# A change to a kernel

A Trainium2 kernel in raw Bass. Each change is traced through the code before it is run; then its result is given, and at the end why.

## The inputs

From the reference program:

~~~python
kernel_name = 'mk_decoder_postln_d1_seqx_r8_675d49'
~~~

The reference program's inputs, by name, type and shape:

~~~text
x: float32 [4, 256, 256]
itok_BxS_13_99985: int32 [4, 256]
ctx_2048: float32 [4, 256, 256]
L0_attn_q_proj: float32 [256, 256]
L0_attn_k_proj: float32 [256, 256]
L0_attn_v_proj: float32 [256, 256]
L0_attn_o_proj: float32 [256, 256]
L0_ffn_Wr: float32 [256, 4]
L0_ffn_br: float32 [4]
L0_ffn_Wg: float32 [4, 256, 1024]
L0_ffn_Wu: float32 [4, 256, 1024]
L0_ffn_Wd: float32 [4, 1024, 256]
~~~

## The kernel

This version passes the check below. Parts that the changes do not touch are left out, as marked.

~~~python
from contextlib import ExitStack
import numpy as np
import concourse.bass as bass
import concourse.mybir as mybir
F32, F16, BF16, I32 = mybir.dt.float32, mybir.dt.float16, mybir.dt.bfloat16, mybir.dt.int32
ALU, ACT, AX = mybir.AluOpType, mybir.ActivationFunctionType, mybir.AxisListType
P = 128
B, S, D = 4, 256, 256
H, DK = 16, 16
E, F = 4, 1024
T = B * S
NT = T // P
TB = S // P
NK = D // P
NF = F // P
NS = NT + E - 1
G = 4
# ... lines 18 to 21 left out
SLOT = 64
ROW = D + 2
VOCAB_PART = 12500 // E
W_SCALE = 256.0
EPS = 1e-5
# ... lines 27 to 34 stand in the diff
NR3 = (E - 1) * T + NS * P
CH = 1024
NCTX = E * NK * D // CH
EW = 2 * NK * F + NF * D
NCH = NCTX + E * EW // CH
RING = 4
# ... lines 41 to 46 stand in the diff
    with ctx:
        def sb(name, shape, dt):
            return ctx.enter_context(nc.sbuf_tensor(name, shape, dt))
        def sem(name):
            return ctx.enter_context(nc.semaphore(name))
        wf_hi = sb("wf_hi", [P, E * EW], F16)
# ... lines 53 to 58 left out
        identF = sb("identF", [P, P], F32)
        identH = sb("identH", [P, P], F16)
        identB = sb("identB", [P, P], BF16)
        before = sb("before", [P, P], F16)
        ones = sb("ones", [P, P], F16)
        maskS = sb("maskS", [P, G, P], BF16)
# ... lines 65 to 81 stand in the diff
        base_e = sb("base_e", [P, E], F32)
        where = sb("where", [P, NS, E], F32)
        pos = sb("pos", [P, NS], F32)
        pos_i = sb("pos_i", [P, NS], I32)
        tile_ge = sb("tile_ge", [P, NS, E - 1], F32)
        tile_e = sb("tile_e", [P, NS], F32)
        tile_i = sb("tile_i", [P, 2, NS], I32)
        wr_sb = sb("wr_sb", [P, NK, E], F32)
        br_sb = sb("br_sb", [P, E], F32)
        lg = sb("lg", [P, NS, E], F32)
        ex = sb("ex", [P, NS, E], F32)
        ohf = sb("ohf", [P, NS, E], F32)
        top = sb("top", [P, NS], F32)
        valid = sb("valid", [P, NS], F32)
        off = sb("off", [P, NS], F32)
# ... lines 97 to 107 left out
        def carve(shape, dt):
            n = int(np.prod(shape))
            size = n * (4 if dt in (F32, I32) else 2)
            a = arena[:, at[0] // 4:(at[0] + size) // 4]
            at[0] += size
            assert at[0] <= ARENA, at[0]
            if dt != F32:
                a = a.bitcast(dt)
            names = "abcd"[:len(shape)]
            return a.rearrange(f"p ({' '.join(names)}) -> p {' '.join(names)}", **dict(zip(names, shape)))
# ... lines 118 to 141 left out
        XS = carve([NS, ROW], F32)
        X2 = carve([NS, ROW], F32)
        a_hi = [carve([NK, P], F16) for _ in range(2)]
        a_lo = [carve([NK, P], F16) for _ in range(2)]
        sg = carve([F], F32)
        hh = carve([F], F32)
# ... lines 148 to 154 stand in the diff
        ps = ctx.enter_context(nc.psum_tensor("ps", [P, 8, 512], F32))
        def ps16(k, rows=slice(0, P)):
            return ps[rows, k, :].bitcast(F16)
        sorted2 = nc.dram_tensor("sorted2", [NS * P, ROW], F32, kind="Internal").ap()
        sorted3 = nc.dram_tensor("sorted3", [NR3, ROW], F32, kind="Internal").ap()
        in_ids, in_wo, in_xtok, in_r = (sem(n) for n in ("in_ids", "in_wo", "in_xtok", "in_r"))
        in_wqkv = [sem(f"in_wqkv{k}") for k in range(NK)]
        in_xT = [sem(f"in_xT{b}") for b in range(B)]
        in_ch = [sem(f"in_ch{r}") for r in range(RING)]
        in_late = [sem(f"in_late{r}") for r in range(LATE)]
        const_z, const_r, const_s, const_m, const_q2, fillrow = (sem(n) for n in (
            "const_z", "const_r", "const_s", "const_m", "const_q2", "fillrow"))
        filled = sem("filled")
        w_hi, w_lo, x_hi, x_lo, c_hi, c_lo = (sem(n) for n in ("w_hi", "w_lo", "x_hi", "x_lo", "c_hi", "c_lo"))
        proj_qk, proj_v, qkv_hi, qkv_lo = (sem(n) for n in ("proj_qk", "proj_v", "qkv_hi", "qkv_lo"))
        kT_rdy, qT_rdy, kT_done, q_even, q_odd = (sem(n) for n in ("kT_rdy", "qT_rdy", "kT_done", "q_even", "q_odd"))
        s_rdy, maxed, m_neg, mT_rdy, mT_done, m_row = (sem(n) for n in (
            "s_rdy", "maxed", "m_neg", "mT_rdy", "mT_done", "m_row"))
        st_rdy, exped, p_lo, av_rdy, o_read, o_norm = (sem(n) for n in (
            "st_rdy", "exped", "p_lo", "av_rdy", "o_read", "o_norm"))
# ... lines 175 to 194 stand in the diff
            return (1, 7, 4, 6)[tt] if tt < 2 * TB else 7
        bank_kT, bank_qT = bank_qk, bank_v
        def bank_mT(b):
# ... lines 198 to 207 left out
        def chunk_src(c):
            return ring[:, (c % RING) * CH:(c % RING + 1) * CH]
        xT_st = ring[:, 0:NK * T].rearrange("p (k t) -> p k t", k=NK)
        wqkv_st = ring[:, NK * T:NK * (T + 3 * D)].rearrange("p (k n) -> p k n", k=NK)
        wo_st = ring[:, NK * (T + 3 * D):NK * (T + 4 * D)].rearrange("p (k n) -> p k n", k=NK)
        xTv_hi = xT_hi[:, :].rearrange("p (k t) -> p k t", k=NK)
# ... lines 214 to 221 stand in the diff
            r = n % RING
            return ring[:, r * CH:(r + 1) * CH], in_ch[r], 16 * (n // RING + 1)
        block = ctx.enter_context(nc.Block())
        @block.sync
        def _(sp):
            sp.dma_start(ids_sb[:, :], ids).then_inc(in_ids, 16)
            sp.dma_start(xT_st[:, :, 0:S], xT[:, :, 0:S]).then_inc(in_xT[0], 16)
            for k in range(NK):
                sp.dma_start(wqkv_st[:, k], wqkvT[:, k]).then_inc(in_wqkv[k], 16)
            for b in range(1, B):
                sp.dma_start(xT_st[:, :, b * S:(b + 1) * S], xT[:, :, b * S:(b + 1) * S]).then_inc(in_xT[b], 16)
            sp.dma_start(wo_st, woT).then_inc(in_wo, 16)
# ... lines 234 to 240 left out
            def load(n):
# ... lines 242 to 253 left out
                dst, arrived, _ = staged(n)
                sp.dma_start(dst, src).then_inc(arrived, 16)
            def max_rows(b):
                sp.wait_ge(mT_done, b + 1)
                for par in range(2):
                    row = par * SLOT + 3 * DK
# ... lines 260 to 273 left out
            sp.wait_ge(scat2, 16 * NT)
            for i in range(NS):
                sp.dma_start(XS[:, i, :], sorted2[i * P:(i + 1) * P, :]).then_inc(ld2[i], 16)
            while n < NCH:
                load(n)
                n += 1
            sp.wait_ge(row_rdy, 1)
            for i in range(NS):
# ... lines 282 to 288 stand in the diff
            links = [0]
            def link(ins):
                links[0] += 1
                ins.then_inc(link_g, 1)
                pool.wait_ge(link_g, links[0])
            g.iota(tiles[:, :], pattern=[[1, NS]], base=0, channel_multiplier=0,
# ... lines 295 to 301 stand in the diff
            g.memset(reset_e[:, :, :], 1.0)
            g.memset(ones[:, :].bitcast(F32), float(np.array([0x3C003C00], np.uint32).view(np.float32)[0]))
            g.memset(identH[:, :].bitcast(F32), 0.0)
# ... lines 305 to 310 stand in the diff
                g.memset(Qs[j][:, :, 3, :], 0.0)
                g.memset(Ks[j][:, :, 3, :], 0.0)
            link(g.affine_select(out=identH[:, :], in_=identH[:, :], compare_op=ALU.not_equal, fill=1.0,
                                 base=0, pattern=[[-1, P]], channel_multiplier=1))
# ... lines 315 to 320 left out
            g.affine_select(out=identB[:, :], in_=identB[:, :], compare_op=ALU.not_equal, fill=1.0,
                            base=0, pattern=[[-1, P]], channel_multiplier=1)
            g.affine_select(out=maskS[:, :, :], in_=maskS[:, :, :], compare_op=ALU.is_ge, fill=NEG,
                            base=0, pattern=[[0, G], [-1, P]], channel_multiplier=1).then_inc(const_m, 1)
            g.memset(identF[:, :], 0.0)
            link(g.memset(maskT[:, :, :].bitcast(F32), 0.0))
            g.affine_select(out=identF[:, :], in_=identF[:, :], compare_op=ALU.not_equal, fill=1.0,
                            base=0, pattern=[[-1, P]], channel_multiplier=1)
            g.affine_select(out=maskT[:, :, :], in_=maskT[:, :, :], compare_op=ALU.is_ge, fill=NEG,
                            base=0, pattern=[[0, G], [1, P]], channel_multiplier=-1).then_inc(const_m, 1)
# ... lines 331 to 343 left out
            def scatter2(b):
                for j in range(TB):
                    tt = TB * b + j
                    pool.wait_ge(x1_rdy, tt + 1)
                    g.indirect_dma_start(sorted2[:, :], bass.IndirectOffsetOnAxis(ap=pos_i[:, tt:tt + 1], axis=0),
                                         X1[:, tt, :], None, bounds_check=NS * P - 1,
                                         oob_is_err=False).then_inc(scat2, 16)
            for n in range(STEPS):
# ... lines 352 to 359 left out
                g.tensor_tensor(Pl[n % 2][:, c], Pf[:, c], Ph[n % 2][:, c], ALU.subtract).then_inc(p_lo, 1)
                if n >= 3 * NG + 1 and n - 3 * NG - 1 < B - 2:
                    if n == 3 * NG + 1:
                        pool.wait_ge(filled, 32)
                        pool.wait_ge(pos_rdy, 1)
                    scatter2(n - 3 * NG - 1)
            pool.wait_ge(mv1, NT - TB)
            inv_std(mv[:, :, 1], TB, rs1)
            scatter2(B - 2)
            pool.wait_ge(mv1, NT)
# ... lines 370 to 386 stand in the diff
                pool.wait_ge(ve3, i + 1)
                g.tensor_tensor(rstd[:, p:p + 1], veps[:, p:p + 1], minus_half[:, 0:1], ALU.pow).then_inc(rs3, 1)
                pool.wait_ge(f3, i + 1)
                g.indirect_dma_start(out, bass.IndirectOffsetOnAxis(ap=out_i[:, p:p + 1], axis=0),
                                     fin[p], None, bounds_check=T - 1,
                                     oob_is_err=False).then_inc(scat_out[p], 16)
# ... lines 393 to 397 left out
        def _(act):
# ... lines 399 to 483 left out
            def exps_router(part):
                first, last = PARTS[part]
# ... lines 486 to 490 left out
            for s in range(NS + 6):
# ... lines 492 to 501 left out
                if 0 <= i < NS:
# ... lines 503 to 505 left out
                    a.activation(sg[:, 0:D], ps[:, 2, 0:D], ACT.Silu, scale=1 / W_SCALE).then_inc(sg2, 1)
                i = s - 2
                if 0 <= i < NS:
# ... lines 509 to 511 left out
                    a.activation(h_hi[:, 0:NK], ps[:, 3, 0:D].rearrange("p (k t) -> p k t", k=NK),
                                 ACT.Copy).then_inc(h2hi, 1)
                i = s - 5
                if 0 <= i < NS:
                    act.wait_ge(x2T_rdy, i + 1)
                    if i >= 1:
# ... lines 518 to 531 stand in the diff
                    act.wait_ge(gu_b, i - 1)
                a.activation(a_hi[p], ps[:, 6, 0:D].rearrange("p (k t) -> p k t", k=NK), ACT.Copy).then_inc(a3hi, 1)
            def silu(i, half):
                act.wait_ge((gu_a, gu_b)[half], i + 1)
                if not (isinstance(i, int) and i < 1):
                    act.wait_ge(h3, 2 * i + half - 1)
                a.activation(sg[:, half * 512:(half + 1) * 512], ps[:, 2 * half, :], ACT.Silu,
                             scale=1 / W_SCALE).then_inc(sg3, 1)
            def h_hi3(i):
                act.wait_ge(h3T, i + 1)
                if not (isinstance(i, int) and i < 1):
                    act.wait_ge(y3, i)
# ... lines 544 to 551 stand in the diff
                if not last:
                    x_hi3(i + 1, 1 - p)
                silu(i, 1)
# ... lines 555 to 561 stand in the diff
            tile(NS - 1, (NS - 1) % 2, last=True)
            act.wait_ge(y3, NS - 1)
            for c in range(2):
                act.wait_ge(endT, c + 1)
                a.activation(h_hi[:, 4 * c:4 * c + 4], ps[:, 4 + c, :].rearrange("p (k t) -> p k t", t=P),
                             ACT.Copy).then_inc(end_hi, 1)
        @block.vector
        def _(dve):
            v = nc.vector
            links = [0]
            def link(ins):
                links[0] += 1
                ins.then_inc(link_v, 1)
                dve.wait_ge(link_v, links[0])
            def split_lo(n):
                dve.wait_ge(c_hi, n + 1)
# ... lines 578 to 585 stand in the diff
                link(v.tensor_tensor(tile_ge[:, :, :], tiles[:, :].unsqueeze(2).to_broadcast([P, NS, E - 1]),
                                     end_e[:, 0:E - 1].unsqueeze(1).to_broadcast([P, NS, E - 1]), ALU.is_ge))
                link(v.reduce_sum(tile_e[:, :], tile_ge[:, :, :], AX.X))
                v.tensor_copy(tile_i[:, which, :], tile_e[:, :]).then_inc(tile_rdy, 1)
            def running():
                link(v.tensor_tensor_scan(run[:, :, :].rearrange("p e i -> p (e i)"),
                                          reset[:, :, :].rearrange("p e i -> p (e i)"),
                                          cnt[:, :, :].rearrange("p e i -> p (e i)"), 0.0, ALU.mult, ALU.add))
            def counts():
                dve.wait_ge(cnt_rdy, 1)
                v.tensor_copy(cum[:, 0:NT, :], ps[:, 7, 0:NT * E].rearrange("p (i e) -> p i e", e=E))
                v.tensor_copy(cnt[:, :, 0:NT], ps[:, 7, 256:256 + NT * E].rearrange("p (i e) -> p e i", e=E)
                              ).then_inc(cnt_sb, 1)
            def slots():
                link(v.tensor_tensor(base_e[:, :], end_e[:, :], nt_e[:, :], ALU.subtract))
                link(v.tensor_tensor(run[:, :, 0:NT], run[:, :, 0:NT], cnt[:, :, 0:NT], ALU.subtract))
                link(v.scalar_tensor_tensor(out=run[:, :, 0:NT], in0=base_e[:, :].unsqueeze(2).to_broadcast([P, E, NT]),
                                            scalar=float(P), in1=run[:, :, 0:NT], op0=ALU.mult, op1=ALU.add))
                link(v.tensor_tensor(where[:, 0:NT, :], cum[:, 0:NT, :],
                                     run[:, :, 0:NT].rearrange("p e i -> p i e"), ALU.add))
# ... lines 606 to 658 stand in the diff
                                     jump[:, 0:E - 1].unsqueeze(1).to_broadcast([P, NS, E - 1]), ALU.mult))
                link(v.reduce_sum(tile_row[:, :], tile_ge[:, :, :], AX.X))
                v.tensor_tensor(row_i[:, :], tile_row[:, :], steps[:, :], ALU.add).then_inc(row_rdy, 1)
# ... lines 662 to 667 left out
            v.tensor_tensor(oh[:, 0:NT, :].rearrange("p i e -> p e i"), ge[:, 0:E, :], ge[:, 1:E + 1, :],
                            ALU.subtract).then_inc(oh_rdy, 1)
# ... lines 670 to 705 left out
            def maxima(b, g):
                n = NG * b + g
                dst = Mx[:, :, :, 2 * g:2 * g + 2].rearrange("p t r a -> p t a r")
# ... lines 709 to 730 left out
            def outputs(b, g):
# ... lines 732 to 742 left out
                dst = On[:, :, g * G * DK:(g + 1) * G * DK]
                for q in range(TB):
                    ins = v.tensor_tensor(dst[:, q].rearrange("p (a c) -> p a c", c=DK), Oa[:, q * G:(q + 1) * G, :],
# ... lines 746 to 800 left out
            for step in range(STEPS):
# ... lines 802 to 825 left out
                if 1 <= step < STEPS - 1 and n < ATT_CHUNKS:
                    split_lo(n)
                    n += 1
                if projected_at(step) is not None:
                    proj_lo(projected_at(step))
# ... lines 831 to 837 stand in the diff
            stats1(B - 2)
            norm1(B - 2)
            o_lo(B - 1)
            split_lo(n)
# ... lines 842 to 844 left out
            norm1(B - 1)
            while n < NCH - LAST:
                split_lo(n)
# ... lines 848 to 860 stand in the diff
                                    a_hi[s % 2], ALU.subtract).then_inc(a2lo, 1)
                j = s - 3
                if 0 <= j < NS:
# ... lines 864 to 866 left out
                    v.scalar_tensor_tensor(out=res[j % 2], in0=ps[:, (4, 7)[j % 2], 0:D], scalar=inv,
                                           in1=XS[:, j, 0:D], op0=ALU.mult, op1=ALU.add).then_inc(r2, 1)
# ... lines 869 to 879 left out
                if 0 <= i < NS:
                    dve.wait_ge(h2hi, i + 1)
                    v.tensor_tensor(h_lo[:, 0:NK], ps[:, 3, 0:D].rearrange("p (k t) -> p k t", k=NK),
                                    h_hi[:, 0:NK], ALU.subtract).then_inc(h2lo, 1)
                if 0 <= j < NS:
                    dve.wait_ge(bn2, j + 1)
                    v.bn_aggr(mv[:, j % 2, :], st[:, j % 2, :]).then_inc(mv2, 1)
                i = s - 4
                if 0 <= i < NS:
# ... lines 889 to 904 stand in the diff
                                a_hi[p], ALU.subtract).then_inc(a3lo, 1)
            def gated(i, half):
                dve.wait_ge(sg3, 2 * i + half + 1)
                if not (isinstance(i, int) and i < 1):
                    dve.wait_ge(h3T, i)
                v.scalar_tensor_tensor(out=hh[:, half * 512:(half + 1) * 512], in0=ps[:, 2 * half + 1, :], scalar=inv,
                                       in1=sg[:, half * 512:(half + 1) * 512],
                                       op0=ALU.mult, op1=ALU.mult).then_inc(h3, 1)
            def h_lo3(i):
                dve.wait_ge(h3hi, i + 1)
                v.tensor_tensor(h_lo, ps[:, 4:6, :].rearrange("p c (k t) -> p (c k) t", t=P), h_hi,
                                ALU.subtract).then_inc(h3lo, 1)
            def statistics(i, p, scattered):
                row = XS[:, bass.ds(i, 1), :].rearrange("p o d -> p (o d)")
                dve.wait_ge(y3, i + 1)
                if scattered is not None:
                    dve.wait_ge(scat_out[p], 16 * scattered)
                v.scalar_tensor_tensor(out=res[p], in0=ps[:, 7, 0:D], scalar=row[:, D + 1:D + 2],
                                       in1=row[:, 0:D], op0=ALU.mult, op1=ALU.add).then_inc(r3, 1)
                dve.wait_ge(r3, i + 1)
                v.bn_stats(st[:, p, :], res[p]).then_inc(bn3, 1)
                dve.wait_ge(bn3, i + 1)
                v.tensor_copy(out_i[:, p:p + 1], row[:, D:D + 1])
                v.bn_aggr(mv[:, p, :], st[:, p, :]).then_inc(mv3, 1)
            def finish(i, p):
                dve.wait_ge(rs3, i + 1)
# ... lines 931 to 950 stand in the diff
            tile(NS - 1, 0, last=True, scattered=(NS - 2) // 2)
            for c in range(2):
                dve.wait_ge(end_hi, c + 1)
                v.tensor_tensor(h_lo[:, 4 * c:4 * c + 4], ps[:, 4 + c, :].rearrange("p (k t) -> p k t", t=P),
                                h_hi[:, 4 * c:4 * c + 4], ALU.subtract).then_inc(end_lo, 1)
# ... lines 956 to 959 left out
        def _(pe):
            t = nc.tensor
            def count(bank, first, last):
                n = (last - first) * E
# ... lines 964 to 969 stand in the diff
                        last = t.matmul(dst, xs(k), ws(k), start=(k == 0 and m == 0), stop=(k == nk - 1 and m == 2))
                return last
            def keep_warm(n, moving, bank=6):
                for _ in range(n):
                    t.matmul(ps[:, bank, 0:moving.shape[-1]], ones[:, :], moving, start=True, stop=True)
            pe.wait_ge(const_r, 1)
            pe.wait_ge(oh_rdy, 1)
# ... lines 977 to 1060 left out
            def values(b, g):
# ... lines 1062 to 1070 left out
                for i in range(G):
                    h = G * g + i
                    for qt, parts in ((0, ((0, 0),)), (1, ((1, 0), (2, 1)))):
                        dst = ps[:, 6, (qt * G + i) * w:(qt * G + i + 1) * w]
# ... lines 1075 to 1156 left out
            experts = [pe.value_load(tile_i[0:1, 0, i:i + 1], min_val=0, max_val=E - 1) for i in range(NS)]
# ... lines 1158 to 1160 left out
            for s in range(NS + 7):
# ... lines 1162 to 1169 left out
                if 0 <= i < NS:
                    if i == 0:
                        pe.wait_ge(c_lo, CTX_AT + NCTX)
                    expert = experts[i]
# ... lines 1174 to 1188 left out
                if 0 <= i < NS:
                    expert = experts[i]
# ... lines 1191 to 1205 left out
                if 0 <= i < NS:
                    if i == 0:
                        pe.wait_ge(in_r, 32)
# ... lines 1209 to 1237 stand in the diff
                    at_ = lambda k, n=n: expert * EW + (n * NK + k) * F + half * 512
                    last = three(ps[:, 2 * half + n, :], lambda k: a_hi[p][:, k], lambda k: a_lo[p][:, k],
                                 lambda k: wf_hi[:, bass.ds(at_(k), 512)],
                                 lambda k: wf_lo[:, bass.ds(at_(k), 512)], NK)
# ... lines 1242 to 1248 stand in the diff
                                       identF[:, :])
# ... lines 1250 to 1290 stand in the diff
                last = t.transpose(ps[:, 4 + k // 4, (k % 4) * P:(k % 4 + 1) * P], hh[:, k * P:(k + 1) * P],
                                   identF[:, :])
                if k % 4 == 3:
                    last.then_inc(endT, 1)
            pe.wait_ge(a3lo, NS)
            keep_warm(WARM_END, wf_hi[:, 0:512])
            pe.wait_ge(mv3, NS - 1)
# ... lines 1298 to 1304 left out
def kernel(x, itok_BxS_13_99985, ctx_2048, L0_attn_q_proj, L0_attn_k_proj, L0_attn_v_proj, L0_attn_o_proj,
# ... lines 1306 to 1315 left out
    wf = [np.concatenate([chunked(np.asarray(w)[e]).reshape(P, -1) for w in (L0_ffn_Wg, L0_ffn_Wu, L0_ffn_Wd)],
                         axis=1) for e in range(E)]
# ... lines 1318 to 1336 left out
~~~

## The check

Each version is built for the chip and then run in the instruction-level simulator with its race detector on. The run must end, and the outputs must be finite and agree with the reference within bounds. A version can fail by a data race, a semaphore race, a deadlock, NaN or inf, wrong values, a read of memory that it has not written, or a refusal by the build. The simulator fills memory that was never written with NaN and refuses most reads of bytes that still belong to an earlier tile. The race detector takes semaphore waits and drains, with what follows from them, as order. Queue order serves between TensorE's matmuls and transposes, except in the row-tile case below; on another engine it does not order a compute instruction's write after an earlier compute instruction's read, whatever the distance. It also counts as data races, when nothing orders them, two engines on one PSUM bank and 32-partition quadrant, reads included; two matmuls from different row tiles of one tiling mode into one bank and quadrant; and two Pool instructions in which different Q7 cores both read or both write the same 16 partitions, the cores being counted from each operand's start partition. A wait on an engine's compute instruction covers its earlier compute instructions. Most reads of SBUF or PSUM bytes last written under another tensor's name are refused, padding included.

## Change 1, to the kernel above

~~~diff
--- before.py
+++ after.py
@@ -27,8 +27,9 @@
 NEG = -3.0e38
 PAD_TOKEN = 4096.0
 NOWHERE = 8192.0
-PARTS = ((0, 7), (7, NS))
-PART_BANK = (6, 1)
+PARTS = ((0, 4), (4, 8), (8, 10), (10, NS))
+PART_BANK = (6, 1, 6, 1)
+WIDE = max(b - a for a, b in PARTS) + 1
 PEEL = 4
 LOOPS = (NS - 1 - PEEL) // 2
 assert PEEL + 2 * LOOPS + 1 == NS
@@ -41,6 +42,8 @@
 LATE = 7
 LAST = 5
 WARM_START, WARM_GAP, WARM_END = 30, 8, 5
+WARM_SCATTER, WARM_LOAD = 10, 6
+SCATTER_LAG = PARTS[0][1] + 3
 DOWN = 2 * NK * F
 def build(nc, x_tok, xT, ids, wqkvT, woT, ctxT, Wr, br, Wf, out):
     ctx = ExitStack()
@@ -65,17 +68,18 @@
         maskT = sb("maskT", [P, G, P], BF16)
         fill = sb("fill", [P, ROW], F32)
         steps = sb("steps", [P, NS], F32)
-        region = sb("region", [P, E], F32)
         tiles = sb("tiles", [P, NS], F32)
-        reset = sb("reset", [P, E, NS], F32)
+        reset = sb("reset", [P, E, NT], F32)
         reset_e = sb("reset_e", [P, NS, E], F32)
-        cum = sb("cum", [P, NS, E], F32)
+        region_h = sb("region_h", [P, WIDE, E], F16)
+        oh_sum = sb("oh_sum", [P, len(PARTS), E], F16)
+        cum = sb("cum", [P, NT, E], F32)
         minus_half = sb("minus_half", [P, NS], F32)
         ids_sb = sb("ids_sb", [P, NT], I32)
         ge = sb("ge", [P, E + 1, NT], F32)
         oh = sb("oh", [P, NS, E], F16)
-        cnt = sb("cnt", [P, E, NS], F32)
-        run = sb("run", [P, E, NS], F32)
+        cnt = sb("cnt", [P, E, NT], F32)
+        run = sb("run", [P, E, NT], F32)
         over = sb("over", [P, E, NT], F32)
         nt_e = sb("nt_e", [P, E], F32)
         end_e = sb("end_e", [P, E], F32)
@@ -148,7 +152,6 @@
         h_hi = carve([NF, P], F16)
         h_lo = carve([NF, P], F16)
         x2T = carve([NK, P], F32)
-        xrow = carve([D], F32)
         res = [carve([D], F32) for _ in range(2)]
         fin = [carve([D], F32) for _ in range(2)]
         late = [carve([CH], F32) for _ in range(LATE)]
@@ -175,20 +178,21 @@
         oT_rdy, oT_hi, oT_lo, wo_rdy, res1, bn1, mv1, rs1, x1_rdy = (sem(n) for n in (
             "oT_rdy", "oT_hi", "oT_lo", "wo_rdy", "res1", "bn1", "mv1", "rs1", "x1_rdy"))
         link_v, link_g = sem("link_v"), sem("link_g")
-        oh_rdy, cnt_rdy, cnt_sb, pos_rdy, tile_rdy = (sem(n) for n in ("oh_rdy", "cnt_rdy", "cnt_sb", "pos_rdy", "tile_rdy"))
+        oh_rdy, sum_rdy, cnt_rdy, cnt_sb, pos_rdy, tile_rdy = (sem(n) for n in (
+            "oh_rdy", "sum_rdy", "cnt_rdy", "cnt_sb", "pos_rdy", "tile_rdy"))
         scat2, scat3 = sem("scat2"), sem("scat3")
         scat_out = [sem(f"scat_out{i}") for i in range(2)]
         ld2 = [sem(f"ld2_{i}") for i in range(NS)]
-        ld3 = [sem(f"ld3_{i}") for i in range(PEEL + 2)]
+        ld3 = [sem(f"ld3_{i}") for i in range(NS)]
         a2T, a2hi, a2lo, z_rdy, sg2, h2, h2T, h2hi, h2lo, y2, r2, bn2, mv2, rs2, x2_rdy, x2T_rdy, x2T_sb, lg_rdy = (
             sem(n) for n in ("a2T", "a2hi", "a2lo", "z_rdy", "sg2", "h2", "h2T", "h2hi", "h2lo", "y2", "r2", "bn2", "mv2",
                              "rs2", "x2_rdy", "x2T_rdy", "x2T_sb", "lg_rdy"))
-        lg_sb, ex_rdy, w_rdy, row_rdy = (sem(n) for n in ("lg_sb", "ex_rdy", "w_rdy", "row_rdy"))
+        lg_sb, ex_rdy, w_rdy, row_rdy, valid_rdy = (sem(n) for n in ("lg_sb", "ex_rdy", "w_rdy", "row_rdy", "valid_rdy"))
         p_lo_last = sem("p_lo_last")
         endT, end_hi, end_lo = sem("endT"), sem("end_hi"), sem("end_lo")
-        a3T, a3hi, a3lo, gu_a, gu_b, sg3, h3, h3T, h3hi, h3lo, y3, r3, bn3, mv3, ve3, xrow_rdy, rs3, f3 = (
+        a3T, a3hi, a3lo, gu_a, gu_b, sg3, h3, h3T, h3hi, h3lo, y3, r3, bn3, mv3, ve3, rs3, f3 = (
             sem(n) for n in ("a3T", "a3hi", "a3lo", "gu_a", "gu_b", "sg3", "h3", "h3T", "h3hi", "h3lo", "y3",
-                             "r3", "bn3", "mv3", "ve3", "xrow_rdy", "rs3", "f3"))
+                             "r3", "bn3", "mv3", "ve3", "rs3", "f3"))
         def bank_qk(tt):
             return (0, 2, 3, 5)[tt] if tt < 2 * TB else 0
         def bank_v(tt):
@@ -214,8 +218,14 @@
         xTv_lo = xT_lo[:, :].rearrange("p (k t) -> p k t", k=NK)
         ATT_CHUNKS = NCH - LATE - RING
         CTX_AT = 8
-        ORDER = list(range(NCTX, NCH))
-        ORDER = ORDER[:CTX_AT] + list(range(NCTX)) + ORDER[CTX_AT:]
+        per = EW // CH
+        gate_up_of = [[NCTX + e * per + c for c in range(DOWN // CH)] for e in range(E)]
+        down_of = [[NCTX + e * per + c for c in range(DOWN // CH, per)] for e in range(E)]
+        ORDER = (gate_up_of[0] + gate_up_of[1] + list(range(NCTX)) + gate_up_of[2] + down_of[0] + gate_up_of[3] +
+                 down_of[1] + down_of[2] + down_of[3])
+        assert ORDER.index(NCTX - 1) == CTX_AT + NCTX - 1
+        assert min(ORDER.index(c) for c in gate_up_of[3] + down_of[3]) >= ATT_CHUNKS
+        assert all(ORDER.index(c) < NCH - LAST for e in range(E) for c in gate_up_of[e])
         def staged(n):
             if n >= NCH - LATE:
                 return late[n - (NCH - LATE)], in_late[n - (NCH - LATE)], 16
@@ -282,7 +292,7 @@
                 row = sp.value_load(row_i[0:1, i:i + 1], min_val=0, max_val=NR3 - P)
                 if i == 0:
                     sp.wait_ge(scat3, 16 * NS)
-                sp.dma_start(XS[:, i, :], sorted3[bass.ds(row, P), :]).then_inc(ld3[min(i, PEEL + 1)], 16)
+                sp.dma_start(XS[:, i, :], sorted3[bass.ds(row, P), :]).then_inc(ld3[i], 16)
         @block.gpsimd
         def _(pool):
             g = nc.gpsimd
@@ -295,7 +305,7 @@
                    allow_small_or_imprecise_dtypes=True)
             g.iota(steps[:, :], pattern=[[P, NS]], base=0, channel_multiplier=0,
                    allow_small_or_imprecise_dtypes=True)
-            g.iota(region[:, :], pattern=[[T, E]], base=0, channel_multiplier=0,
+            g.iota(region_h[:, :, :], pattern=[[0, WIDE], [T // P, E]], base=0, channel_multiplier=0,
                    allow_small_or_imprecise_dtypes=True)
             g.memset(cnt[:, :, :], 0.0)
             g.memset(reset[:, :, :], 1.0)
@@ -305,6 +315,7 @@
             link(g.memset(before[:, :].bitcast(F32), 0.0))
             g.memset(reset[:, :, 0:1], 0.0)
             g.memset(reset_e[:, :, 0:1], 0.0)
+            g.memset(region_h[:, WIDE - 1, :], 0.0)
             g.affine_select(out=before[:, :], in_=before[:, :], compare_op=ALU.is_ge, fill=1.0,
                             base=0, pattern=[[-1, P]], channel_multiplier=1).then_inc(const_r, 1)
             for j in range(2):
@@ -370,17 +381,28 @@
             inv_std(mv[:, :, 1], TB, rs1)
             scatter2(B - 1)
             for i in range(NS):
+                pool.wait_ge(ld2[i], 16)
+            g.tensor_scalar(valid[:, :], XS[:, :, D], float(T), None, ALU.is_lt).then_inc(valid_rdy, 1)
+            g.tensor_copy(X2[:, :, D:D + 1], XS[:, :, D:D + 1]).then_inc(valid_rdy, 1)
+            pool.wait_ge(valid_rdy, 1)
+            g.tensor_scalar(off[:, :], valid[:, :], -NOWHERE, NOWHERE, ALU.mult, ALU.add).then_inc(valid_rdy, 1)
+            pool.wait_ge(valid_rdy, 3)
+            def scatter3(i):
+                part = sum(i >= b for _, b in PARTS)
+                pool.wait_ge(pos_rdy, part + 2)
+                pool.wait_ge(w_rdy, part + 1)
+                g.indirect_dma_start(sorted3[:, :], bass.IndirectOffsetOnAxis(ap=pos_i[:, i:i + 1], axis=0),
+                                     X2[:, i, :], None, bounds_check=NR3 - 1,
+                                     oob_is_err=False).then_inc(scat3, 16)
+            for i in range(NS):
                 pool.wait_ge(mv2, i + 1)
                 link(g.tensor_scalar(veps[:, i % 2:i % 2 + 1], mv[:, i % 2, 1:2], EPS, None, ALU.add))
                 g.tensor_tensor(rstd[:, i % 2:i % 2 + 1], veps[:, i % 2:i % 2 + 1], minus_half[:, 0:1],
                                 ALU.pow).then_inc(rs2, 1)
-            for part, (first, last) in enumerate(PARTS):
-                pool.wait_ge(pos_rdy, part + 2)
-                pool.wait_ge(w_rdy, part + 1)
-                for i in range(first, last):
-                    g.indirect_dma_start(sorted3[:, :], bass.IndirectOffsetOnAxis(ap=pos_i[:, i:i + 1], axis=0),
-                                         X2[:, i, :], None, bounds_check=NR3 - 1,
-                                         oob_is_err=False).then_inc(scat3, 16)
+                if i >= SCATTER_LAG:
+                    scatter3(i - SCATTER_LAG)
+            for i in range(NS - SCATTER_LAG, NS):
+                scatter3(i)
             def back(i, p):
                 pool.wait_ge(mv3, i + 1)
                 g.tensor_scalar(veps[:, p:p + 1], mv[:, p, 1:2], EPS, None, ALU.add).then_inc(ve3, 1)
@@ -518,14 +540,10 @@
                         act.wait_ge(lg_rdy, i)
                     a.activation(x2T, ps[:, 5, 0:D].rearrange("p (k t) -> p k t", k=NK),
                                  ACT.Copy).then_inc(x2T_sb, 1)
-                for part, (_, last) in enumerate(PARTS[:-1]):
+                for part, (_, last) in enumerate(PARTS):
                     if s == last + 6:
                         exps_router(part)
             exps_router(len(PARTS) - 1)
-            def x_row(i):
-                act.wait_ge(a3T, i)
-                a.activation(xrow, XS[:, bass.ds(i, 1), 0:D].rearrange("p o d -> p (o d)"),
-                             ACT.Copy).then_inc(xrow_rdy, 1)
             def x_hi3(i, p):
                 act.wait_ge(a3T, i + 1)
                 if not (isinstance(i, int) and i < 2):
@@ -544,8 +562,6 @@
                 a.activation(h_hi, ps[:, 4:6, :].rearrange("p c (k t) -> p (c k) t", t=P),
                              ACT.Copy).then_inc(h3hi, 1)
             def tile(i, p, first=False, last=False):
-                if not isinstance(i, int):
-                    x_row(i + 1)
                 silu(i, 0)
                 if not first:
                     h_hi3(i - 1)
@@ -555,7 +571,6 @@
             x_hi3(0, 0)
             for i in range(PEEL):
                 tile(i, i % 2, first=i == 0)
-            act.wait_ge(ld3[PEEL + 1], 16 * (NS - PEEL - 1))
             with act.Fori(0, LOOPS) as it:
                 for p in range(2):
                     tile(2 * it + PEEL + p, p)
@@ -578,8 +593,8 @@
                 v.scalar_tensor_tensor(out=chunk_dst(ORDER[n], False), in0=staged(n)[0], scalar=W_SCALE,
                                        in1=chunk_dst(ORDER[n], True), op0=ALU.mult,
                                        op1=ALU.subtract).then_inc(c_lo, 1)
-            def slot_tiles(which, n):
-                link(v.tensor_tensor(over[:, :, :], run[:, :, n - 1:n].to_broadcast([P, E, NT]),
+            def slot_tiles(which, totals):
+                link(v.tensor_tensor(over[:, :, :], totals.to_broadcast([P, E, NT]),
                                      steps[:, 0:NT].unsqueeze(1).to_broadcast([P, E, NT]), ALU.is_gt))
                 link(v.reduce_sum(nt_e[:, :], over[:, :, :], AX.X))
                 link(v.tensor_tensor_scan(end_e[:, :], reset[:, 0, 1:1 + E], nt_e[:, :], 0.0, ALU.mult, ALU.add))
@@ -606,53 +621,49 @@
                 link(v.tensor_tensor(where[:, 0:NT, :], where[:, 0:NT, :], oh[:, 0:NT, :], ALU.mult))
                 link(v.reduce_sum(pos[:, 0:NT], where[:, 0:NT, :], AX.X))
                 v.tensor_copy(pos_i[:, 0:NT], pos[:, 0:NT]).then_inc(pos_rdy, 1)
-            def logits(part):
-                r = slice(*PARTS[part])
-                n = r.stop - r.start
-                dve.wait_ge(lg_rdy, r.stop)
+            def counted(part):
+                n = PARTS[part][1] - PARTS[part][0]
+                return ps[:, PART_BANK[part], 256:256 + (n + 1) * E].rearrange("p (i e) -> p i e", e=E)
+            def route(part):
+                first, last = PARTS[part]
+                r, n = slice(first, last), last - first
+                dve.wait_ge(lg_rdy, last)
                 dve.wait_ge(in_r, 32)
-                v.tensor_scalar(valid[:, r], XS[:, r, D], float(T), None, ALU.is_lt)
-                v.tensor_copy(X2[:, r, D:D + 1], XS[:, r, D:D + 1])
                 link(v.tensor_tensor(lg[:, r, :], ps[:, PART_BANK[part], 0:n * E].rearrange("p (i e) -> p i e", e=E),
                                      br_sb[:, :].unsqueeze(1).to_broadcast([P, n, E]), ALU.add))
                 link(v.tensor_reduce(top[:, r], lg[:, r, :], AX.X, ALU.max))
-                v.tensor_tensor(lg[:, r, :], lg[:, r, :], top[:, r].unsqueeze(2).to_broadcast([P, n, E]),
-                                ALU.subtract).then_inc(lg_sb, 1)
-            def top_expert(part):
-                r = slice(*PARTS[part])
-                n = r.stop - r.start
-                dve.wait_ge(lg_sb, part + 1)
-                link(v.tensor_scalar(ohf[:, r, :], lg[:, r, :], 0.0, None, ALU.is_ge))
+                peak = top[:, r].unsqueeze(2).to_broadcast([P, n, E])
+                link(v.tensor_tensor(ohf[:, r, :], lg[:, r, :], peak, ALU.is_ge))
                 link(v.tensor_tensor_scan(where[:, r, :].rearrange("p i e -> p (i e)"),
                                           reset_e[:, r, :].rearrange("p i e -> p (i e)"),
                                           ohf[:, r, :].rearrange("p i e -> p (i e)"), 0.0, ALU.mult, ALU.add))
                 link(v.scalar_tensor_tensor(out=ohf[:, r, :], in0=where[:, r, :], scalar=1.0, in1=ohf[:, r, :],
                                             op0=ALU.is_equal, op1=ALU.mult))
+                if part == 0:
+                    dve.wait_ge(valid_rdy, 3)
                 v.tensor_tensor(oh[:, r, :], ohf[:, r, :], valid[:, r].unsqueeze(2).to_broadcast([P, n, E]),
                                 ALU.mult).then_inc(oh_rdy, 1)
-            def top_weight(part):
-                r = slice(*PARTS[part])
-                dve.wait_ge(ex_rdy, part + 1)
-                v.tensor_scalar(off[:, r], valid[:, r], -NOWHERE, NOWHERE, ALU.mult, ALU.add)
-                link(v.reduce_sum(top[:, r], ex[:, r, :], AX.X))
-                link(v.reciprocal(top[:, r], top[:, r]))
-                v.tensor_scalar(X2[:, r, D + 1], top[:, r], 1 / W_SCALE, None, ALU.mult).then_inc(w_rdy, 1)
+                v.tensor_tensor(lg[:, r, :], lg[:, r, :], peak, ALU.subtract).then_inc(lg_sb, 1)
+                if part + 1 < len(PARTS):
+                    dve.wait_ge(oh_rdy, part + 2)
+                    with nc.allow_low_precision(reason="whole numbers up to NS are exact in float16"):
+                        v.tensor_reduce(oh_sum[:, part, :], oh[:, 0:last, :].rearrange("p i e -> p e i"), AX.X,
+                                        ALU.add).then_inc(sum_rdy, 1)
             def places(part):
                 first, last = PARTS[part]
                 r, n = slice(first, last), last - first
                 dve.wait_ge(cnt_rdy, part + 2)
-                dve.wait_ge(scat2, 16 * NT)
-                v.tensor_copy(cnt[:, :, r], ps[:, PART_BANK[part], 256:256 + n * E].rearrange("p (i e) -> p e i", e=E))
-                link(v.tensor_tensor(cum[:, r, :], ps[:, PART_BANK[part], 0:n * E].rearrange("p (i e) -> p i e", e=E),
-                                     region[:, :].unsqueeze(1).to_broadcast([P, n, E]), ALU.add))
-                running()
-                link(v.tensor_tensor(cum[:, r, :], cum[:, r, :], cnt[:, :, r].rearrange("p e i -> p i e"),
-                                     ALU.subtract))
-                link(v.tensor_tensor(where[:, r, :], cum[:, r, :],
-                                     run[:, :, r].rearrange("p e i -> p i e"), ALU.add))
-                link(v.tensor_tensor(where[:, r, :], where[:, r, :], oh[:, r, :], ALU.mult))
+                if part == 0:
+                    dve.wait_ge(scat2, 16 * NT)
+                link(v.tensor_tensor(where[:, r, :], counted(part)[:, 0:n, :], oh[:, r, :], ALU.mult))
                 link(v.reduce_sum(pos[:, r], where[:, r, :], AX.X))
                 v.tensor_tensor(pos_i[:, r], pos[:, r], off[:, r], ALU.add).then_inc(pos_rdy, 1)
+            def top_weight(part):
+                r = slice(*PARTS[part])
+                dve.wait_ge(ex_rdy, part + 1)
+                link(v.reduce_sum(top[:, r], ex[:, r, :], AX.X))
+                link(v.reciprocal(top[:, r], top[:, r]))
+                v.tensor_scalar(X2[:, r, D + 1], top[:, r], 1 / W_SCALE, None, ALU.mult).then_inc(w_rdy, 1)
             def tile_rows():
                 link(v.tensor_scalar(jump[:, :], nt_e[:, :], float(-P), float(T), ALU.mult, ALU.add))
                 link(v.tensor_tensor(tile_ge[:, :, :], tile_ge[:, :, :],
@@ -831,7 +842,7 @@
                 if step == 3 * NG - 1:
                     dve.wait_ge(cnt_sb, 1)
                     running()
-                    slot_tiles(0, NT)
+                    slot_tiles(0, run[:, :, NT - 1:NT])
                 elif step == 3 * NG:
                     slots()
             outputs(B - 1, NG - 1)
@@ -848,13 +859,6 @@
                 n += 1
             inv = 1 / W_SCALE
             for s in range(NS + 6):
-                for part, (_, last) in enumerate(PARTS[:-1]):
-                    if s == last + 6:
-                        logits(part)
-                        top_expert(part)
-                    elif s == last + 7:
-                        top_weight(part)
-                        places(part)
                 if s < NS:
                     dve.wait_ge(a2hi, s + 1)
                     v.tensor_tensor(a_lo[s % 2], ps[:, 0, 0:D].rearrange("p (k t) -> p k t", k=NK),
@@ -889,16 +893,20 @@
                     dve.wait_ge(rs2, i + 1)
                     v.tensor_scalar(X2[:, i, 0:D], res[i % 2], mv[:, i % 2, 0:1], rstd[:, i % 2:i % 2 + 1],
                                     ALU.subtract, ALU.mult).then_inc(x2_rdy, 1)
+                for part, (_, last) in enumerate(PARTS):
+                    if s == last + 6:
+                        route(part)
+                    elif s == last + 7:
+                        places(part)
+                        top_weight(part)
             last = len(PARTS) - 1
-            logits(last)
-            top_expert(last)
+            places(last - 1)
+            top_weight(last - 1)
+            route(last)
+            places(last)
             top_weight(last)
-            places(last)
-            slot_tiles(1, NS)
+            slot_tiles(1, counted(last)[:, PARTS[last][1] - PARTS[last][0], :].unsqueeze(2))
             tile_rows()
-            while n < NCH:
-                split_lo(n)
-                n += 1
             def x_lo3(i, p):
                 dve.wait_ge(a3hi, i + 1)
                 v.tensor_tensor(a_lo[p], ps[:, 6, 0:D].rearrange("p (k t) -> p k t", k=NK),
@@ -931,20 +939,30 @@
                 dve.wait_ge(mv3, i + 1)
                 v.tensor_scalar(fin[p], res[p], mv[:, p, 0:1], rstd[:, p:p + 1],
                                 ALU.subtract, ALU.mult).then_inc(f3, 1)
-            def tile(i, p, first=False, last=False, scattered=None):
+            def tile(i, p, last=False, scattered=None):
                 gated(i, 0)
-                if not first:
-                    h_lo3(i - 1)
+                h_lo3(i - 1)
                 if not last:
                     x_lo3(i + 1, 1 - p)
                 gated(i, 1)
-                if not first:
-                    statistics(i - 1, 1 - p, scattered)
-                if not first and not last:
+                statistics(i - 1, 1 - p, scattered)
+                if not last:
                     finish(i - 1, 1 - p)
             x_lo3(0, 0)
-            for i in range(PEEL):
-                tile(i, i % 2, first=i == 0, scattered=(i - 1) // 2 if i >= 3 else None)
+            for _ in range(2):
+                split_lo(n)
+                n += 1
+            gated(0, 0)
+            x_lo3(1, 1)
+            for _ in range(2):
+                split_lo(n)
+                n += 1
+            gated(0, 1)
+            while n < NCH:
+                split_lo(n)
+                n += 1
+            for i in range(1, PEEL):
+                tile(i, i % 2, scattered=(i - 1) // 2 if i >= 3 else None)
             with dve.Fori(0, LOOPS) as it:
                 for p in range(2):
                     tile(2 * it + PEEL + p, p, scattered=it + (PEEL + p - 1) // 2)
@@ -964,6 +982,22 @@
                 onehot = oh[:, first:last, :].rearrange("p i e -> p (i e)")
                 t.matmul(ps[:, bank, 0:n], before[:, :], onehot, start=True, stop=True)
                 t.matmul(ps[:, bank, 256:256 + n], ones[:, :], onehot, start=True, stop=True).then_inc(cnt_rdy, 1)
+            def rank(part):
+                first, last = PARTS[part]
+                n = last - first
+                dst = ps[:, PART_BANK[part], 256:256 + (n + 1) * E].rearrange("p (i e) -> p i e", e=E)
+                t.matmul(dst, ones[:, :], region_h[:, WIDE - 1 - n:WIDE, :], start=True, stop=False)
+                if part:
+                    pe.wait_ge(sum_rdy, part)
+                    t.matmul(dst, ones[:, :], oh_sum[:, part - 1, :].unsqueeze(1).to_broadcast([P, n + 1, E]),
+                             start=False, stop=False)
+                pe.wait_ge(oh_rdy, part + 2)
+                t.matmul(dst[:, 0:n, :], before[:, :], oh[:, first:last, :], start=False, stop=False)
+                for j in range(n):
+                    last_one = t.matmul(dst[:, j + 1:n + 1, :], ones[:, :],
+                                        oh[:, first + j, :].unsqueeze(1).to_broadcast([P, n - j, E]),
+                                        start=False, stop=j == n - 1)
+                last_one.then_inc(cnt_rdy, 1)
             def three(dst, x_h, x_l, w_h, w_l, nk):
                 for k in range(nk):
                     for m, (xs, ws) in enumerate(((x_h, w_h), (x_h, w_l), (x_l, w_h))):
@@ -1209,29 +1243,22 @@
                     pe.wait_ge(x2T_sb, i + 1)
                     part = sum(i >= last for _, last in PARTS)
                     bank, col = PART_BANK[part], i - PARTS[part][0]
+                    if part >= 2 and col == 0:
+                        pe.wait_ge(pos_rdy, part)
                     for k in range(NK):
                         last = t.matmul(ps[:, bank, col * E:(col + 1) * E], x2T[:, k], wr_sb[:, k, :],
                                         start=(k == 0), stop=(k == NK - 1))
                     last.then_inc(lg_rdy, 1)
-                for part, (first, last) in enumerate(PARTS[:-1]):
+                for part, (_, last) in enumerate(PARTS):
                     if s == last + 6:
-                        pe.wait_ge(oh_rdy, part + 2)
-                        count(PART_BANK[part], first, last)
-            pe.wait_ge(oh_rdy, len(PARTS) + 1)
-            count(PART_BANK[-1], *PARTS[-1])
-            def expert_of(i):
-                return pe.value_load(tile_i[0:1, 1, bass.ds(i, 1)], min_val=0, max_val=E - 1)
+                        rank(part)
+            rank(len(PARTS) - 1)
             def x_T3(i):
-                if isinstance(i, int):
-                    pe.wait_ge(ld3[i], 16)
-                    rows = XS[:, i, :]
-                else:
-                    pe.wait_ge(xrow_rdy, i - PEEL)
-                    rows = xrow
-                if not (isinstance(i, int) and i < 1):
+                pe.wait_ge(ld3[i], 16)
+                if i >= 1:
                     pe.wait_ge(a3lo, i)
                 for k in range(NK):
-                    last = t.transpose(ps[:, 6, k * P:(k + 1) * P], rows[:, k * P:(k + 1) * P], identF[:, :])
+                    last = t.transpose(ps[:, 6, k * P:(k + 1) * P], XS[:, i, k * P:(k + 1) * P], identF[:, :])
                 last.then_inc(a3T, 1)
             def gate_up(p, half, expert):
                 for n in range(2):
@@ -1242,7 +1269,7 @@
                 last.then_inc((gu_a, gu_b)[half], 1)
             def h_T3(i):
                 pe.wait_ge(h3, 2 * i + 2)
-                if not (isinstance(i, int) and i < 1):
+                if i >= 1:
                     pe.wait_ge(h3lo, i)
                 for k in range(NF):
                     last = t.transpose(ps[:, 4 + k // 4, (k % 4) * P:(k % 4 + 1) * P], hh[:, k * P:(k + 1) * P],
@@ -1250,41 +1277,39 @@
                 last.then_inc(h3T, 1)
             def down(i, expert):
                 pe.wait_ge(h3lo, i + 1)
-                if not (isinstance(i, int) and i < 1):
+                if i == 0:
+                    pe.wait_ge(c_lo, NCH)
+                else:
                     pe.wait_ge(mv3, i)
                 three(ps[:, 7, 0:D], lambda k: h_hi[:, k], lambda k: h_lo[:, k],
                       lambda k: wf_hi[:, bass.ds(expert * EW + DOWN + k * D, D)],
                       lambda k: wf_lo[:, bass.ds(expert * EW + DOWN + k * D, D)], NF).then_inc(y3, 1)
-            def tile(i, p, before=None, first=False, last=False):
-                expert = expert_of(i)
+            def tile(i):
+                p = i % 2
                 pe.wait_ge(a3lo, i + 1)
-                if not first:
+                if i >= 1:
                     pe.wait_ge(h3, 2 * i)
-                gate_up(p, 0, expert)
-                if not first:
+                gate_up(p, 0, experts[i])
+                if i >= 1:
                     h_T3(i - 1)
-                if not last:
+                if i + 1 < NS:
                     x_T3(i + 1)
-                gate_up(p, 1, expert)
-                if not first:
-                    down(i - 1, expert_of(i - 1) if before is None else before)
-                return expert
+                gate_up(p, 1, experts[i])
+                if i >= 1:
+                    down(i - 1, experts[i - 1])
             pe.wait_ge(pos_rdy, len(PARTS) + 1)
-            keep_warm(2 * WARM_GAP, wf_hi[:, 0:512])
+            keep_warm(WARM_SCATTER, wf_hi[:, 0:512])
+            pe.wait_ge(tile_rdy, 2)
+            experts = [pe.value_load(tile_i[0:1, 1, i:i + 1], min_val=0, max_val=E - 1) for i in range(NS)]
             pe.wait_ge(scat3, 16 * NS)
-            keep_warm(WARM_GAP + 2, wf_hi[:, 0:512])
-            pe.wait_ge(tile_rdy, 2)
-            pe.wait_ge(c_lo, NCH)
+            keep_warm(WARM_LOAD, wf_hi[:, 0:512])
+            pe.wait_ge(c_lo, NCH - LAST)
             pe.wait_ge(lg_sb, len(PARTS))
             x_T3(0)
             keep_warm(WARM_GAP // 2, wf_hi[:, 0:512], bank=4)
-            expert = tile(0, 0, first=True)
-            for i in range(1, PEEL):
-                expert = tile(i, i % 2, before=expert)
-            with pe.Fori(0, LOOPS) as it:
-                expert = tile(2 * it + PEEL, 0)
-                tile(2 * it + PEEL + 1, 1, before=expert)
-            expert = tile(NS - 1, (NS - 1) % 2, last=True)
+            for i in range(NS):
+                tile(i)
+            expert = experts[NS - 1]
             pe.wait_ge(h3, 2 * NS)
             pe.wait_ge(h3lo, NS - 1)
             for k in range(NF):
~~~

### Trace

1. The diff, hunk by hunk.
- PARTS goes from two to four: (0,4),(4,8),(8,10),(10,NS); PART_BANK (6,1,6,1); WIDE is the longest part plus 1. With T=1024, NT=8, NS=11, so lengths are 4,4,2,1 and WIDE=5. SCATTER_LAG=7.
- Buffers: `region` goes, `region_h` [P,5,4] F16 and `oh_sum` [P,4,4] F16 arrive; `cum`, `cnt`, `run`, `reset` shrink to NT; `xrow` goes.
- Semaphores: `sum_rdy`, `valid_rdy` added, `xrow_rdy` removed, `ld3` becomes one per tile.
- ORDER of weight chunks changes.
- Pool: region_h iota and memset, valid/off/X2 id column, scatter3 interleaved.
- Act: exps_router for all parts, x_row removed.
- DVE: route, places, top_weight, slot_tiles(totals), late split_lo moved.
- PE: rank, unrolled tail, expert registers loaded up front.

2. ORDER. EW = 2·2·1024+8·256 = 6144, per = 6 chunks, DOWN = 4096 so 4 gate/up and 2 down per expert. NCTX = 4·2·256/1024 = 2, NCH = 26, ATT_CHUNKS = 26-7-4 = 15. Order: g0(0-3), g1(4-7), ctx(8,9), g2(10-13), d0(14,15), g3(16-19), d1(20,21), d2, d3(24,25). The first assert: index of chunk 1 is 9 = 8+2-1, holds. The second: minimum of g3 is 16 ≥ 15, holds. The third: 19 < 21, holds. All 26 chunks occur once.

3. Late chunks: `while n < NCH - LAST` leaves n=21. The new DVE code does two after x_lo3(0,0), two after x_lo3(1,1), then one: 21..25. PE waits `c_lo, NCH - LAST` = 21 before gate_up, whose chunks all have indices under 20. down(0) waits c_lo 26. Does split_lo need Act's c_hi at a point blocked by PE? The Act lines for those splits are left out; Act's high halves precede the expert tail in the printed structure only by inference.

4. Deadlock around down(0). PE tile(1): gate_up(1,0) needs h3≥2, so both gated(0,·); then h_T3(0), x_T3(2), gate_up, then down(0) waits c_lo 26. DVE: x_lo3(1) needs a3hi 2, from Act tile(0) after x_T3(1), issued in PE tile(0). gated(0,1) then the remaining split, then tile(1). No cycle: split_lo depends on c_hi only.

5. valid and off on Pool. `valid` reads XS[:, :, D] after all ld2; valid_rdy 1, then the X2 id copy 2, then `pool.wait_ge(valid_rdy, 1)` before off. Can that wait be met by the copy rather than by the valid write? Both are on Pool and the increments come from two instructions; the check says a wait on an instruction covers earlier ones of that engine, and the program order makes the first increment the valid one. Yet the Trainium skill states that Q7 cores run independently, while completion gates the semaphore on all eight cores. Two instructions with increments on one queue finish in issue order under the strict FIFO the skill gives GPSIMD. Partitions are core-native, so valid to off is also same core. Then wait 3, and DVE waits 3 at part 0 before reading valid. `off` is read in places after that. X2's id column D is Pool-written, and X2[:, i, 0:D] and column D+1 are DVE-written: disjoint bytes. Closes.

6. XS on Pool: does anything write XS before or at that time? ld2 writes XS from sorted2, ld3 later after scat3. Row loads wait scat3 16·NS, and every scatter comes after Pool's valid reads, in Pool order with valid_rdy 3. XS's readers of columns 0:D (PE a2T, DVE res) precede through x2 and w_rdy. The arena overlap of XS with attention buffers is governed by sp.wait scat2. X2 column D is written by Pool earlier than before: do attention buffers under X2 still have readers? scat2 complete implies x1_rdy for all tiles, and ld2 follows scat2, so norm1 has ended. Other arena occupants are in left-out lines; DVE's X2 writes at s≈4 rest on the same state.

7. scatter3(i) in the stats loop: at i=7, scatter3(0) needs pos_rdy 2 and w_rdy 1. Part 0 places run at DVE s=last+7=11. Pool at i=7 has issued rs2 for 7. DVE iteration s=11 handles x2 item s-4=7 before places(0), and aggregates item j=s-3=8 (mv2 9) before that. DVE needs rs2 8 at s=11, given by Pool i=7 before scatter3(0). At s=12, x2 item 8 needs rs2 9, from Pool i=8 after scatter3(0), which needs only s=11. Then scatter3(1..3) use part 0. i=10: scatter3(3). After the loop: scatter3(4): part 1, places at s=last+7=15. Pool has no further dues. No cycle.

8. DVE route(0) at s=10: needs lg_rdy 4. The PE s loop runs logits for item i; x2_rdy 4 comes at s=7, x2T at s-5 in Act and lg at PE about s-6, so tile 3 lies near PE s=9. rank(0) comes at PE s=10 and needs oh_rdy 2, from DVE route(0) at s=10, after DVE's s=10 steps. Those need PE steps issued at s≤10 before rank in order. rank(1) at s=14 waits sum_rdy 1 and oh_rdy 3. DVE s=16 exists (range 17): part 2's route at last+6=16; places(1) at 15; part 2's places at 17 lies past the range, done after the loop as places(last-1), top_weight(last-1). Part 3: last+6=17, also after. All four are covered once. PE range(NS+7)=18: s==17 would run rank(3) at s==last+6=17, since the loop is now `enumerate(PARTS)` with all parts.

9. That matters: PE's loop includes s=17, and afterwards `rank(len(PARTS) - 1)` is called again. Is s=17 reached? The printed header is `for s in range(NS + 7):`, NS=11, so s runs 0..17, and PARTS[3][1]+6=17 matches. But NS first: NT + E - 1 = 8+3 = 11. So rank(3) would run twice. The same question for Act: range(NS+6)=0..16, so s==17 is not reached there and exps_router(3) runs once. On DVE range(NS+6) also ends at 16. Is lg for tile 10 in PE at s=16 or 17? With the old form `PARTS[:-1]` the last part was excluded, then counted after. The loop position: logits at i=s-6 or s-7; Act's router at last+6 and PE's count at last+6 suit either.

10. Consequence of rank(3) twice. First run: start=True on bank 1 columns 256.., waits sum_rdy 3, oh_rdy 5, increments cnt_rdy to 5. DVE places(3) waits cnt_rdy 5, then reads `counted(3)` in bank 1, and slot_tiles reads it again. The second rank(3): its waits sum_rdy 3 and oh_rdy 5 are already met, so it issues at once, writing bank 1 all quadrants, with nothing ordering it against DVE's reads of bank 1 in places(3) and slot_tiles. The next PE wait on DVE is `pos_rdy, len(PARTS)+1`, after. The skill page on PSUM says any TensorE write against a VectorE read on one bank and quadrant collides.

11. Is the doubled run certain? DVE passes cnt_rdy 5 after the first rank; the second's writes share bank 1 with no wait. A race detector taking only waits and drains, with what follows from them, as order between engines sees it. Had the loop variable s ended at 16, it would close; the header printed is NS+7.

12. Other points. Bank 1, part 1's logits at 0 and part 3's: PE `part >= 2 and col == 0` waits pos_rdy part, i.e. 2 and 3; pos_rdy 1 is the first slots, so places(0), places(1) are done, and their lg reads with them. While rank(0) or logits write bank 6 or 1, is DVE reading it? route(0) reads bank 6 while PE writes tiles 4.. into bank 1; closes. fp16 oh_sum holds whole numbers up to 8; allowed by the context manager. region_h row 4 zero after a linked iota; sums of 128·8=1024 per expert region through ones are exact.

13. Forecast: order, deadlock and values close, while the last part's rank is issued twice by `s == last + 6` at s=17 and again after the loop, the second overwriting bank 1 under DVE's reads. A data race is the first failure expected.

Verdict before the run: it fails with a data race (chance of passing: 10 in 100).

### Result

The version failed with a data race.

~~~text
PsumBankConflict: PSUM bank conflict (core 0): DVE READ(ps) and the earlier PE WRITE(ps) both use PSUM bank 6, partitions 0-31, and nothing orders them: the earlier instruction is PE instruction #1347 and engine DVE is only synchronized with PE instructions through #1342.
Prior Instruction I-4008 :  PE Matmult out=[dt.float32@ps_set+3328:[[4096, 128], [1, 20]]] in=[dt.float16@region_h_set:[[20, 128], [1, 20]], dt.float16@ones_set:[[128, 128], [1, 128]]] start_tensor_calc=True stop_tensor_calc=False tile_size=(128, 128) tile_position=(0, 0) 
Current Instruction I-1751 : DVE TensorTensor wait:S[in_r]>=32 out=[dt.float32@lg_set:[[44, 128], [1, 16]]] in=[dt.float32@ps_set+3072:[[4096, 128], [1, 16]], dt.float32@br_sb_set:[[4, 128], [0, 4], [1, 4]]] op=AluOpType.add  update:S[link_v]++1
~~~

## Trying a fix

The message sets a DVE read of `ps` bank 6, columns 0 to 15, against an earlier PE write at 3328, column 256 of that bank. The read is `route(0)` adding `br_sb` to the logits. The write is the `region_h` matmul of 20 columns that opens `rank(0)`. PE issues it straight after the logits, while `pe.wait_ge(oh_rdy, part + 2)` stands below it; the removed `count` call came after that wait. Every part has this slip. The wait has to precede the first matmul, because DVE raises `oh_rdy` after its linked logits read. Separately, as steps 9 to 11 hold, `range(NS + 7)` reaches s=17, so `rank(3)` is issued there and again after the loop; the trailing call has to go.

~~~diff
--- before.py
+++ after.py
@@ -987,4 +987,5 @@
                 n = last - first
                 dst = ps[:, PART_BANK[part], 256:256 + (n + 1) * E].rearrange("p (i e) -> p i e", e=E)
+                pe.wait_ge(oh_rdy, part + 2)
                 t.matmul(dst, ones[:, :], region_h[:, WIDE - 1 - n:WIDE, :], start=True, stop=False)
                 if part:
@@ -992,5 +993,4 @@
                     t.matmul(dst, ones[:, :], oh_sum[:, part - 1, :].unsqueeze(1).to_broadcast([P, n + 1, E]),
                              start=False, stop=False)
-                pe.wait_ge(oh_rdy, part + 2)
                 t.matmul(dst[:, 0:n, :], before[:, :], oh[:, first:last, :], start=False, stop=False)
                 for j in range(n):
@@ -1253,5 +1253,4 @@
                     if s == last + 6:
                         rank(part)
-            rank(len(PARTS) - 1)
             def x_T3(i):
                 pe.wait_ge(ld3[i], 16)
~~~

Each `rank` now starts only after DVE has read that part's logits, and the last part is ranked once, so bank 1 stays still under `places(3)` and `slot_tiles`. The moved wait asks nothing of DVE that `rank` did not already need, so no new cycle arises; `cnt_rdy` still reaches 5. The remaining risk is a later fault in left-out lines, such as another use of bank 6 now that part 2 returns to it. Chance of passing: 82 in 100.

The patched version passed the check.

The run confirms the patch: the bank 6 conflict is gone and no later fault shows; the patched version was not run on a chip. It cures the fault. The hunk removing the trailing `rank` was never tested alone, so its need rests on the code; restoring `PARTS[:-1]` in the PE loop would mend the same place. Given up is the chance to issue the `region_h` and `oh_sum` matmuls before DVE raises that part's `oh_rdy`.

## Why change 1 failed

The deciding rule, from the check and from the Trainium skill's page "PSUM — Partial Sum Buffer", goes by bank and quadrant: disjoint columns of one bank do not keep two engines apart. Before the change, the wait on `oh_rdy` stood before `count`, so both of its matmuls came after DVE's logits read.

The doubled `rank(3)` falls under the same rule: a repeated write to a bank and quadrant that another engine reads must be ordered before or after those reads, directly or through other waits, and waits met before the reads do not order it after them.

The results would be at risk on a chip too if the accesses overlap: the PSUM page gives `PSUM_COLLISION` and wrong read data. Not run there.

The trace in hindsight. The forecast was right by a wrong cause. Step 10 decided it, on the doubled `rank(3)` in bank 1; the message names a conflict in bank 6. That second fault is real in the printed code, though no message shows it, and the patched version lacks it.
Step 8, "needs oh_rdy 2": only the `before` matmul of `rank(0)` and those after it waited for that.
Step 12, "route(0) reads bank 6 while PE writes tiles 4.. into bank 1; closes": PE also writes bank 6 with `region_h`.
Step 12, "whole numbers up to 8": part 2 sums `oh[:, 0:last, :]` with last = 10, so up to 10.
Steps 3, 6 and 9 leaned partly on left-out lines.

To carry over. When a group of matmuls gains a new first matmul, check that the wait releasing the bank from its other readers stands before that one, going by bank and quadrant rather than by columns; and when a loop loses its `[:-1]`, recount its last trip against the call after it.
